# Causal and full attention over image tokens, then a batch-normalised recurrence

A Trainium2 kernel in Tile, and a series of changes to it. Each change is traced through the code, then its result is given.

The fast path takes eight images of 128 channels and 48 by 48 tokens, cut into `NQ` = 6 chunks of 384 tokens, with `LS` = 24 tokens per segment and `SJ` = 16 segments per chunk. TensorE does projections, scores and products into PSUM, ScalarE the exponentials and many copies, VectorE the norms and 32 by 32 transposes, GpSimd the powers. Side work is held in `Stream` chains: `run` emits one step, `tick` emits ready steps between the main matmuls, and `advance` and `finish` force a chain forward. `chunk_tile`, given a holder, records for each tag the chain and step count of the slot's last holder and advances that chain before the slot is taken again, while `Full.keep` finishes the previous chunk's chain before it touches `t2c`. Tile adds semaphores and slot waits; a segmented recurrence then reads `wx` and `t2_d`.

## The inputs

The reference program's inputs, by name, type and shape:

~~~text
x: float32 [8, 128, 48, 48]
L0_conv_Wq: float32 [128, 160]
L0_conv_bq: float32 [128]
L0_conv_Wk: float32 [128, 160]
L0_conv_bk: float32 [128]
L0_conv_Wv: float32 [128, 160]
L0_conv_bv: float32 [128]
L1_ffn_W: float32 [128, 128]
L1_ffn_V: float32 [128, 128]
L1_ffn_gamma: float32 [128]
L1_ffn_beta: float32 [128]
~~~

## The kernel

This version passes the check below. Parts that the changes do not touch are left out, as marked.

~~~python
import math
from collections import deque
from contextlib import ExitStack
from functools import partial
import numpy as np
import concourse.bass as bass
import concourse.tile as tile
from concourse import mybir
from concourse.bass import ds, ts
from concourse.masks import make_identity
from concourse._compat import with_exitstack
F32 = mybir.dt.float32
AF = mybir.ActivationFunctionType
ALU = mybir.AluOpType
AX = mybir.AxisListType
PSUM = bass.MemoryType.PSUM
DRAM = bass.MemoryType.DRAM
EMB = 16
NPE = 2 * EMB
GROUPS = 32
MASKED = -10000.0
SEGS = 96
SEG_GROUPS = 3
STATE_TOL = 1e-5
LOGIT_BOUND = 60.0
LN_SHIFT = -64.0
# ... lines 27 to 41 left out
def general_path(ctx: ExitStack, tc: tile.TileContext, x, wq, bq, wk, bk, wv, bv, w_ffn, v_ffn, gamma, beta, pe, out):
    nc = tc.nc
    B, C, H, W = x.shape
    N = H * W
    P = 128
    assert C == P and N % P == 0
    NB = N // P
    CH = 512
    QC = 384
    NQ = N // QC
    QB = QC // P
    SCALE = 1.0 / math.sqrt(P)
    x_v = x.rearrange("b c h w -> b c (h w)")
    cpool = ctx.enter_context(tc.tile_pool(name="const", bufs=1))
    dpool = ctx.enter_context(tc.tile_pool(name="dram", bufs=1, space=DRAM))
    xs = cpool.tile([P, N, B], F32, tag="xs", name="xs")
    t2_d = dpool.tile([P, B, N], F32, tag="t2_d", name="t2_d")
    ident = cpool.tile([P, P], F32, tag="ident", name="ident")
    make_identity(nc, ident)
    ones = cpool.tile([P, P], F32, tag="ones", name="ones")
    nc.gpsimd.memset(ones, 1.0)
    mhalf = cpool.tile([P, QB], F32, tag="mhalf", name="mhalf")
    nc.gpsimd.memset(mhalf, -0.5)
    stats = cpool.tile([P, B * NQ, 6], F32, tag="stats", name="stats")
    w1 = cpool.tile([P, P], F32, tag="w1", name="w1")
    w1T = cpool.tile([P, P], F32, tag="w1T", name="w1T")
    vT_f = cpool.tile([P, P], F32, tag="vT_f", name="vT_f")
    nc.scalar.dma_start(w1, w_ffn)
    gb = cpool.tile([P, 2], F32, tag="gb", name="gb")
    nc.scalar.dma_start(gb[:, 0:1], gamma.rearrange("(c o) -> c o", o=1))
    nc.scalar.dma_start(gb[:, 1:2], beta.rearrange("(c o) -> c o", o=1))
    def rsqrt(pool, out_ap, var_ap, eps, tag):
        n = out_ap.shape[-1]
        ve = pool.tile([P, n], F32, tag=f"ve_{tag}", name=f"ve_{tag}")
        nc.vector.tensor_scalar_add(ve, var_ap, eps)
        nc.gpsimd.tensor_tensor(out_ap, ve, mhalf[:, :n], ALU.pow)
    with ExitStack() as actx:
        apool = actx.enter_context(tc.tile_pool(name="aconst", bufs=1))
        big = actx.enter_context(tc.tile_pool(name="big", bufs=1))
        big2 = actx.enter_context(tc.tile_pool(name="big2", bufs=2))
        prow = actx.enter_context(tc.tile_pool(name="prow", bufs=7))
        ptp = actx.enter_context(tc.tile_pool(name="ptp", bufs=3))
        pl1 = actx.enter_context(tc.tile_pool(name="pl1", bufs=4))
        work = actx.enter_context(tc.tile_pool(name="work", bufs=2))
        small = actx.enter_context(tc.tile_pool(name="small", bufs=3))
        ps_s = actx.enter_context(tc.tile_pool(name="ps_s", bufs=4, space=PSUM))
        ps_t = actx.enter_context(tc.tile_pool(name="ps_t", bufs=2, space=PSUM))
        ps_o = actx.enter_context(tc.tile_pool(name="ps_o", bufs=2, space=PSUM))
        def psum_s(name):
            return ps_s.tile([P, CH], F32, tag="s", name=name)
        def psum_t(name):
            return ps_t.tile([P, CH], F32, tag="t", name=name)
        def psum_o(name):
            return ps_o.tile([P, CH], F32, tag="o", name=name)
        xbuf = {}
        def load_x(b):
            xbuf[b] = big2.tile([P, N], F32, tag="x", name=f"x_{b}")
# ... lines 99 to 101 left out
        pe_sb = apool.tile([NPE + 1, N], F32, tag="pe", name="pe_sb")
        nc.scalar.dma_start(pe_sb, pe)
        cg = C // GROUPS
        grp = apool.tile([P, P], F32, tag="grp", name="grp")
# ... lines 106 to 113 left out
        tril = apool.tile([P, P], F32, tag="tril", name="tril")
# ... lines 115 to 118 left out
        fill = apool.tile([P, P], F32, tag="fill", name="fill")
# ... lines 120 to 123 left out
        masked = apool.tile([P, 1], F32, tag="masked", name="masked")
        nc.gpsimd.memset(masked, MASKED)
        shift = apool.tile([P, 1], F32, tag="shift", name="shift")
        nc.gpsimd.memset(shift, LN_SHIFT)
        wT = apool.tile([P, 3, P], F32, tag="wT", name="wT")
        wpT = apool.tile([NPE + 1, 3, P], F32, tag="wpT", name="wpT")
        for j, (w, bias) in enumerate(((wq, bq), (wk, bk), (wv, bv))):
            wn = work.tile([P, CH], F32, tag="lr", name=f"wn_{j}")
# ... lines 132 to 138 left out
        vn = work.tile([P, CH], F32, tag="lr", name="vn")
# ... lines 140 to 146 left out
        def pop(n=1):
            for _ in range(n):
                if pend:
                    pend.popleft()()
        xnbuf = {}
        def group_norm(b):
            xt = xbuf[b]
            c = {}
            def part1():
                st = small.tile([P, NQ, 6], F32, tag="gn_st", name=f"gn_st_{b}")
                for j in range(NQ):
                    nc.vector.bn_stats(st[:, j, :], xt[:, ts(j, QC)])
                mv = small.tile([P, 2], F32, tag="gn_mv", name=f"gn_mv_{b}")
                nc.vector.bn_aggr(mv, st)
                c["mv"] = mv
            def part2():
# ... lines 163 to 165 left out
                mg = small.tile([P, 1], F32, tag="gn_mg", name=f"gn_mg_{b}")
                nc.vector.tensor_copy(mg, tp[:, 0:1])
                d = small.tile([P, 1], F32, tag="gn_d", name=f"gn_d_{b}")
                nc.vector.tensor_sub(d, mv[:, 0:1], mg)
                e = small.tile([P, 1], F32, tag="gn_e", name=f"gn_e_{b}")
                nc.vector.scalar_tensor_tensor(e, d, d, mv[:, 1:2], ALU.mult, ALU.add)
                c["mg"], c["e"] = mg, e
            def part3():
                tp = psum_t(f"gn_v_{b}")
                nc.tensor.matmul(tp[:, 0:1], grp, c["e"], start=True, stop=True)
                rs = small.tile([P, 1], F32, tag="gn_rs", name=f"gn_rs_{b}")
                rsqrt(small, rs, tp[:, 0:1], 1e-5, "gn")
                c["rs"] = rs
            def part4():
                xn = big2.tile([P, N], F32, tag="xhat", name=f"xn_{b}")
# ... lines 181 to 183 left out
        def project(b):
            xn = xnbuf.pop(b)
            q = big.tile([P, N], F32, tag="q", name=f"q_{b}")
            k = big.tile([P, N], F32, tag="k", name=f"k_{b}")
            vT = big.tile([P, N], F32, tag="vT", name=f"vT_{b}")
            for n0 in range(0, N, CH):
                n = min(CH, N - n0)
                for j, dst, scale in ((0, q, SCALE), (1, k, 1.0), (2, vT, 1.0)):
                    ps = psum_s(f"pj_{b}_{n0}_{j}")
                    if j < 2:
                        nc.tensor.matmul(ps[:, :n], wT[:, j, :], xn[:, ds(n0, n)], start=True, stop=False)
                        nc.tensor.matmul(ps[:, :n], wpT[:, j, :], pe_sb[:, ds(n0, n)], start=False, stop=True)
                    else:
                        for m in range(0, n, P):
                            nc.tensor.matmul(ps[:, ds(m, P)], xn[:, ds(n0 + m, P)], wT[:, j, :], start=True, stop=False)
                            nc.tensor.matmul(ps[:, ds(m, P)], pe_sb[:, ds(n0 + m, P)], wpT[:, j, :], start=False, stop=True)
                    tmp = work.tile([P, CH], F32, tag="lr", name=f"lr_{b}_{n0}_{j}")
                    nc.scalar.activation(tmp[:, :n], ps[:, :n], AF.Copy, scale=0.01 * scale)
                    nc.vector.scalar_tensor_tensor(dst[:, ds(n0, n)], ps[:, :n], scale, tmp[:, :n], ALU.mult, ALU.max)
                    pop()
            pop(len(pend))
            return q, k, vT
        def causal_attention(b, q, k, vT):
            xt = xbuf[b]
            xhT = big.tile([P, NB, P], F32, tag="xhT", name=f"xhT_{b}")
            xh = big2.tile([P, N], F32, tag="xhat", name=f"xh_{b}")
            done = [0]
            def chunks(i):
                return [(m0, min(CH, (i + 1) * P - m0)) for m0 in range(0, (i + 1) * P, CH)]
            def scores(i):
                cm = small.tile([P, 8], F32, tag="cm", name=f"cm_{b}_{i}")
                nm = small.tile([P, 1], F32, tag="nm", name=f"nm_{b}_{i}")
# ... lines 216 to 228 left out
            def exponentials(i, ss, nm):
                cs = small.tile([P, 8], F32, tag="cs", name=f"cs_{b}_{i}")
                ps = []
                for j, (m0, n) in enumerate(chunks(i)):
                    p = prow.tile([P, CH], F32, tag="p", name=f"p_{b}_{i}_{j}")
# ... lines 234 to 240 left out
            def attend(i, ps, cs):
                o = psum_o(f"o_{b}_{i}")
                ch = chunks(i)
                def transposed(j):
# ... lines 245 to 248 left out
                    pT = ptp.tile([P, CH], F32, tag="pT", name=f"pT_{b}_{i}_{j}")
                    nc.vector.tensor_copy(pT[:, :n], tp[:, :n])
                    return pT
                def product(j, pT):
                    m0, n = ch[j]
                    for m in range(0, n, P):
                        blk = (m0 + m) // P
                        nc.tensor.matmul(o[:, 0:P], pT[:, ds(m, P)], vT[:, ts(blk, P)], start=(blk == 0), stop=(blk == i))
# ... lines 257 to 264 left out
                l = small.tile([P, 1], F32, tag="l", name=f"l_{b}_{i}")
# ... lines 266 to 269 left out
                rl = small.tile([P, 1], F32, tag="rl", name=f"rl_{b}_{i}")
                nc.vector.reciprocal(rl, l)
                on = work.tile([P, P], F32, tag="on", name=f"on_{b}_{i}")
                nc.vector.tensor_scalar_mul(on, o[:, 0:P], rl)
                return on
            def tail(i, on):
# ... lines 276 to 280 left out
                def tokens():
# ... lines 282 to 284 left out
                    st = small.tile([P, 6], F32, tag="st", name=f"st_{b}_{i}")
                    nc.vector.bn_stats(st, xhT[:, i, :])
                    mv = small.tile([P, 2], F32, tag="mv", name=f"mv_{b}_{i}")
                    nc.vector.bn_aggr(mv, st)
                    rs = small.tile([P, 1], F32, tag="rs", name=f"rs_{b}_{i}")
                    rsqrt(small, rs, mv[:, 1:2], 1e-5, "l1")
                    c["mv"], c["rs"] = mv, rs
                def normed():
                    nc.vector.tensor_scalar(xhT[:, i, :], xhT[:, i, :], c["mv"][:, 0:1], c["rs"], ALU.subtract, ALU.mult)
                def back():
                    tp = psum_t(f"tb_{b}_{i}")
                    nc.tensor.transpose(tp[:, 0:P], xhT[:, i, :], ident)
                    nc.scalar.copy(xh[:, ts(i, P)], tp[:, 0:P])
                    done[0] += 1
# ... lines 299 to 313 left out
        def full_attention(b, xhT, xh, done):
            xt = xbuf[b]
            LAG = 2
            def tail(j, o, acc):
                c = {}
                cols = ts(j, QC)
                def residual():
                    tp = psum_t(f"dn_{b}_{j}")
                    nc.tensor.matmul(tp[:, :QC], ones, acc, start=True, stop=True)
                    r = work.tile([P, QC], F32, tag="r", name=f"r_{b}_{j}")
                    nc.vector.reciprocal(r, tp[:, :QC])
                    nc.vector.tensor_mul(r, o[:, :QC], r)
                    t2 = work.tile([P, QC], F32, tag="t2", name=f"t2_{b}_{j}")
# ... lines 327 to 329 left out
                def tokens():
# ... lines 331 to 333 left out
                    x2 = work.tile([P, QC], F32, tag="x2", name=f"x2_{b}_{j}")
                    nc.vector.tensor_copy(x2, tp[:, :QC])
                    mv = small.tile([P, QB, 2], F32, tag="mv2", name=f"mv2_{b}_{j}")
                    for g in range(QB):
                        st = small.tile([P, 6], F32, tag="st2", name=f"st2_{b}_{j}_{g}")
                        nc.vector.bn_stats(st, x2[:, ts(g, P)])
                        nc.vector.bn_aggr(mv[:, g, :], st)
                    rs = small.tile([P, QB], F32, tag="rs2", name=f"rs2_{b}_{j}")
                    rsqrt(small, rs, mv[:, :, 1], 1e-5, "l2")
                    c["x2"], c["mv"], c["rs"] = x2, mv, rs
                def normed():
                    x2 = c["x2"]
                    for g in range(QB):
                        nc.vector.tensor_scalar(
                            x2[:, ts(g, P)], x2[:, ts(g, P)], c["mv"][:, g, 0:1], c["rs"][:, g : g + 1], ALU.subtract, ALU.mult
                        )
                def back():
                    tp = psum_t(f"t2b_{b}_{j}")
                    for g in range(QB):
                        nc.tensor.transpose(tp[:, ts(g, P)], c["x2"][:, ts(g, P)], ident)
                    nc.scalar.copy(xs[:, cols, b], tp[:, :QC])
                def statistics():
                    tp = psum_t(f"wx_{b}_{j}")
                    nc.tensor.matmul(tp[:, :QC], w1T, xs[:, cols, b], start=True, stop=True)
                    nc.vector.bn_stats(stats[:, b * NQ + j, :], tp[:, :QC])
                return [residual, tokens, normed, back, statistics]
            for j in range(NQ):
                o = psum_o(f"o1_{b}_{j}")
                acc = work.tile([P, QC], F32, tag="acc", name=f"acc_{b}_{j}")
                ps = {}
                for m in range(NB + LAG):
                    if m < NB:
# ... lines 366 to 369 left out
                        p = pl1.tile([P, QC], F32, tag="p1", name=f"p1_{b}_{j}_{m}")
# ... lines 371 to 391 left out
    LS = N // SEGS
    TS = 8 * LS
    TZ = CH // B
    with ExitStack() as rctx:
        rc = rctx.enter_context(tc.tile_pool(name="rconst", bufs=1))
        rp = rctx.enter_context(tc.tile_pool(name="rp", bufs=3))
        ps_z = rctx.enter_context(tc.tile_pool(name="ps_z", bufs=3, space=PSUM))
        ps_w = rctx.enter_context(tc.tile_pool(name="ps_w", bufs=1, space=PSUM))
        t2buf = {}
        def load_t2(j):
            t2buf[j] = rp.tile([P, B, TS], F32, tag="t2r", name=f"t2r_{j}")
            nc.sync.dma_start(t2buf[j], t2_d[:, :, ts(j, TS)])
        load_t2(0)
        load_t2(1)
        mv = rc.tile([P, 2], F32, tag="bn_mv", name="bn_mv")
        nc.vector.bn_aggr(mv, stats)
        a = rc.tile([P, 1], F32, tag="bn_a", name="bn_a")
        rsqrt(rc, a, mv[:, 1:2], 1e-5, "bn")
        nc.vector.tensor_mul(a, a, gb[:, 0:1])
        c = rc.tile([P, 1], F32, tag="bn_c", name="bn_c")
        nc.vector.tensor_mul(c, mv[:, 0:1], a)
        nc.vector.tensor_sub(c, gb[:, 1:2], c)
        wa = rc.tile([P, P], F32, tag="wa", name="wa")
        nc.vector.tensor_scalar_mul(wa, w1, a)
        pw = ps_w.tile([P, CH], F32, tag="w", name="pw")
        nc.tensor.transpose(pw[:, 0:P], wa, ident)
        nc.tensor.transpose(pw[0:1, P : 2 * P], c, ident)
        waT = rc.tile([P, P], F32, tag="waT", name="waT")
        nc.vector.tensor_copy(waT, pw[:, 0:P])
        crow = rc.tile([1, P], F32, tag="crow", name="crow")
        nc.vector.tensor_copy(crow, pw[0:1, P : 2 * P])
        orow = rc.tile([1, CH], F32, tag="orow", name="orow")
        nc.vector.memset(orow, 1.0)
        def inputs(j):
            z = ps_z.tile([P, TZ, B], F32, tag="z", name=f"z_{j}")
# ... lines 427 to 429 left out
        y0 = rc.tile([P, B], F32, tag="y0", name="y0")
# ... lines 431 to 433 left out
        for t in range(N):
# ... lines 435 to 440 left out
            if ss == 0:
                y = rp.tile([P, TS, B], F32, tag="y", name=f"y_{jj}")
# ... lines 443 to 447 left out
            if ss == TS - 1:
                o = rp.tile([P, LS, B, TS // LS], F32, tag="res", name=f"res_{jj}")
# ... lines 450 to 455 left out
class Chain:
    def __init__(self, steps, at):
        self.steps, self.at, self.done = deque(steps), at, 0
class Stream:
    HOP = 0.15
    def __init__(self):
        self.now, self.chains = 0.0, []
        self.free = {"DVE": 0.0, "ACT": 0.0, "POOL": 0.0}
    def spend(self, cost, ready=0.0):
        self.now = max(self.now, ready) + cost
        return self.now
    def then(self, at, ops):
        for engine, us in ops:
            if engine:
                at = max(at + self.HOP, self.free[engine]) + us
                self.free[engine] = at
            else:
                at += us
        return at + self.HOP
    def add(self, steps, after=0.0):
        chain = Chain(steps, self.now + after)
        self.chains.append(chain)
        return chain
    def run(self, chain):
        work, cost, ops = chain.steps.popleft()
        chain.done += 1
# ... lines 482 to 486 left out
    def tick(self):
        for _ in range(2):
# ... lines 489 to 491 left out
            self.run(ready[0])
    def advance(self, chain, done):
        while chain.done < done:
            self.run(chain)
    def finish(self, chain):
        while chain.steps:
            self.run(chain)
        self.now = max(self.now, chain.at)
@with_exitstack
def fast_path(ctx: ExitStack, tc: tile.TileContext, x, pe, w_ffn, out, x_tok, w_qkv, w_pos, v_t, gamma_beta, flag):
    nc = tc.nc
    B, C, H, W = x.shape
    N = H * W
    P = 128
    assert C == P and N % P == 0
    NB = N // P
    CH = 512
    QC = 384
    NQ = N // QC
    QB = QC // P
    SCALE = 1.0 / math.sqrt(P)
    US = 4 / 2400.0
    x_v = x.rearrange("b c h w -> b c (h w)")
    cpool = ctx.enter_context(tc.tile_pool(name="const", bufs=1))
    dpool = ctx.enter_context(tc.tile_pool(name="dram", bufs=1, space=DRAM))
    LS = N // SEGS
    SG = SEGS // SEG_GROUPS
    SJ = QC // LS
    wx = cpool.tile([P, LS, B, SEGS], F32, tag="wx", name="wx")
    t2_d = dpool.tile([SEG_GROUPS, P, LS, B, SG], F32, tag="t2_d", name="t2_d")
    LM = LS - 4
    posb_d = dpool.tile([P, NQ, 3, QC], F32, tag="posb_d", name="posb_d")
    SQ = 32
    R = P // SQ
    ident = cpool.tile([P, P], F32, tag="ident", name="ident")
    make_identity(nc, ident)
    ones = cpool.tile([P, 1], F32, tag="ones", name="ones")
    nc.gpsimd.memset(ones, 1.0)
    mhalf = cpool.tile([P, QB], F32, tag="mhalf", name="mhalf")
    nc.gpsimd.memset(mhalf, -0.5)
    stats = cpool.tile([P, B * NQ, 6], F32, tag="stats", name="stats")
    bound = cpool.tile([P, B], F32, tag="bound", name="bound")
    w1 = cpool.tile([P, P], F32, tag="w1", name="w1")
    w1T = cpool.tile([P, P], F32, tag="w1T", name="w1T")
    vT_f = cpool.tile([P, P], F32, tag="vT_f", name="vT_f")
    gb = cpool.tile([P, 2], F32, tag="gb", name="gb")
    def rsqrt(pool, out_ap, var_ap, eps, tag):
        n = out_ap.shape[-1]
        ve = pool.tile([P, n], F32, tag=f"ve_{tag}", name=f"ve_{tag}")
        nc.vector.tensor_scalar_add(ve, var_ap, eps)
        nc.gpsimd.tensor_tensor(out_ap, ve, mhalf[:, :n], ALU.pow)
    with ExitStack() as actx:
        apool = actx.enter_context(tc.tile_pool(name="aconst", bufs=1))
        big = actx.enter_context(tc.tile_pool(name="big", bufs=1))
        t1p = actx.enter_context(tc.tile_pool(name="t1p", bufs=NQ))
        pp = actx.enter_context(tc.tile_pool(name="pp", bufs=6))
        pbp = actx.enter_context(tc.tile_pool(name="pbp", bufs=2))
        tpool = actx.enter_context(tc.tile_pool(name="tpool", bufs=2))
        gpool = actx.enter_context(tc.tile_pool(name="gpool", bufs=3))
        qp = actx.enter_context(tc.tile_pool(name="qp", bufs=4))
        work = actx.enter_context(tc.tile_pool(name="work", bufs=2))
        work1 = actx.enter_context(tc.tile_pool(name="work1", bufs=1))
        small = actx.enter_context(tc.tile_pool(name="small", bufs=3))
        small2 = actx.enter_context(tc.tile_pool(name="small2", bufs=2))
        ps_s = actx.enter_context(tc.tile_pool(name="ps_s", bufs=4, space=PSUM))
        ps_o = actx.enter_context(tc.tile_pool(name="ps_o", bufs=2, space=PSUM))
        ps_t = actx.enter_context(tc.tile_pool(name="ps_t", bufs=2, space=PSUM))
        def psum_s(name):
            return ps_s.tile([P, CH], F32, tag="s", name=name)
        def psum_t(name):
            return ps_t.tile([P, CH], F32, tag="t", name=name)
        holders = {}
        def chunk_tile(tag, name, holder=None, steps=0, bufs=2):
            if holder is not None:
                before = holders.setdefault(tag, deque([({}, 0)] * bufs))
                old, n = before.popleft()
                before.append((holder, steps))
                if "chain" in old:
                    st.advance(old["chain"], n)
            return (work if bufs == 2 else work1).tile([P, QC], F32, tag=tag, name=name)
        def psum_o(name):
            return ps_o.tile([P, CH], F32, tag="o", name=name)
        xbuf = {}
        def load_x(b, pieces=2):
            xbuf[b] = big.tile([P, N], F32, tag="x", name=f"x_{b}")
# ... lines 577 to 580 left out
        grp = apool.tile([P, P], F32, tag="grp", name="grp")
# ... lines 582 to 589 left out
        triu = apool.tile([P, P], F32, tag="triu", name="triu")
# ... lines 591 to 594 left out
        shift = apool.tile([P, 1], F32, tag="shift", name="shift")
        nc.gpsimd.memset(shift, LN_SHIFT)
        wT = apool.tile([P, 3, P], F32, tag="wT", name="wT")
        pe_sb = [gpool.tile([P, N // 2], F32, tag="g", name=f"pe_{h}") for h in range(2)]
        wpT = tpool.tile([P, N // 2], F32, tag="t", name="wpT")[:, : 3 * P].rearrange("p (j c) -> p j c", j=3)
# ... lines 600 to 606 left out
        def ffn_weights():
            s = small.tile([P, 1], F32, tag="gn_d", name="w_sum")
# ... lines 609 to 614 left out
        same = apool.tile([P, R, SQ], F32, tag="same", name="same")
# ... lines 616 to 620 left out
        mine = apool.tile([P, NQ - 1, R, QB], F32, tag="mine", name="mine")
# ... lines 622 to 631 left out
        EARLY = 3
        norm_of = {}
        def group_norm(b):
            xt = xbuf[b]
            c = {}
            def part1():
                gs = small2.tile([P, NQ, 6], F32, tag="gn_st", name=f"gn_st_{b}")
                for j in range(NQ):
                    nc.vector.bn_stats(gs[:, j, :], xt[:, ts(j, QC)])
                mv = small.tile([P, 2], F32, tag="gn_mv", name=f"gn_mv_{b}")
                nc.vector.bn_aggr(mv, gs)
                c["mv"] = mv
            def part2():
# ... lines 645 to 647 left out
                mg = small.tile([P, 1], F32, tag="gn_mg", name=f"gn_mg_{b}")
                nc.vector.tensor_copy(mg, tp[:, 0:1])
                d = small.tile([P, 1], F32, tag="gn_d", name=f"gn_d_{b}")
                nc.vector.tensor_sub(d, mv[:, 0:1], mg)
                e = small.tile([P, 1], F32, tag="gn_e", name=f"gn_e_{b}")
                nc.vector.scalar_tensor_tensor(e, d, d, mv[:, 1:2], ALU.mult, ALU.add)
                c["mg"], c["e"] = mg, e
            def part3():
                tp = psum_t(f"gn_v_{b}")
                nc.tensor.matmul(tp[:, 0:1], grp, c["e"], start=True, stop=True)
                rs = small.tile([P, 1], F32, tag="gn_rs", name=f"gn_rs_{b}")
                rsqrt(small, rs, tp[:, 0:1], 1e-5, "gn")
                norm_of[b] = c["mg"], rs
            return [(part1, 0.0, [("DVE", 3.6)]), (part2, 0.15, [("DVE", 0.6)]), (part3, 0.15, [("DVE", 0.15), ("POOL", 0.9)])]
        keys, vals, queries, largest, projected = {}, {}, {}, {}, {}
        pos, pos_loads, made = {}, {}, {}
        def positions(n, j):
            if j == 0:
                if n < 2:
                    pos[0, n] = made[n] = pbp.tile([P, 3, QC], F32, tag="pb", name=f"pb_0_{n}")
                else:
                    made[n] = tpool.tile([P, 3 * QC], F32, tag="t", name=f"pb_0_{n}").rearrange("p (j c) -> p j c", j=3)
            pe_c = pe_sb[n // (NQ // 2)][: NPE + 1, ts(n % (NQ // 2), QC)]
            ps = psum_s(f"pb_{n}_{j}")
            if j < 2:
                nc.tensor.matmul(ps[:, :QC], wpT[: NPE + 1, j, :], pe_c, start=True, stop=True)
            else:
                for m in range(0, QC, P):
                    nc.tensor.matmul(ps[:, ds(m, P)], pe_c[:, ds(m, P)], wpT[: NPE + 1, j, :], start=True, stop=True)
            nc.scalar.copy(made[n][:, j, :], ps[:, :QC])
            if j == 2:
                nc.sync.dma_start(posb_d[:, n], made[n])
        def load_positions(b, n):
            def f():
                if b == 0:
                    st.advance(making, 3 * (n - 1))
                pos[b, n] = pbp.tile([P, 3, QC], F32, tag="pb", name=f"pb_{b}_{n}")
                nc.sync.dma_start(pos[b, n], posb_d[:, n])
            if b < B:
                pos_loads[b, n] = st.add([(f, 0.0, [])], st.free["DVE"] - st.now)
        def project(b, n):
            cols = ts(n, QC)
            c = {}
            def normed():
                if n > 1:
                    st.finish(projected[b, n - 2])
                if (b, n) in pos_loads:
                    st.finish(pos_loads[b, n])
                c["pb"] = pos.pop((b, n))
                if n == 0:
                    keys[b] = big.tile([P, N], F32, tag="k", name=f"k_{b}")
                    vals[b] = big.tile([P, N], F32, tag="vT", name=f"vT_{b}")
                    largest[b] = small2.tile([P, 2, NQ], F32, tag="largest", name=f"largest_{b}")
                mg, rs = norm_of[b]
                c["xn"] = chunk_tile("xn", f"xn_{b}_{n}", c, 4)
                nc.vector.tensor_scalar(c["xn"], xbuf[b][:, cols], mg, rs, ALU.subtract, ALU.mult)
            def part(j):
                def f():
                    xn = c["xn"]
                    ps = psum_s(f"pj_{b}_{n}_{j}")
                    if j < 2:
                        nc.tensor.matmul(ps[:, :QC], wT[:, j, :], xn, start=True, stop=True)
                    else:
                        for m in range(0, QC, P):
                            nc.tensor.matmul(ps[:, ds(m, P)], xn[:, ds(m, P)], wT[:, j, :], start=True, stop=True)
                    z = chunk_tile("z", f"z_{b}_{n}_{j}")
                    nc.vector.tensor_add(z, ps[:, :QC], c["pb"][:, j, :])
                    if j == 0:
                        queries[b, n] = qp.tile([P, QC], F32, tag="q", name=f"q_{b}_{n}")
                    dst = (queries[b, n], keys[b][:, cols], vals[b][:, cols])[j]
                    nc.vector.scalar_tensor_tensor(dst, z, 0.01, z, ALU.mult, ALU.max)
                    c[j] = dst
                    if j == 2:
                        for i in range(2):
                            nc.vector.tensor_reduce(
                                largest[b][:, i, n : n + 1], c[i], AX.X, ALU.max, apply_absolute_value=True
                            )
                        load_positions(*divmod(b * NQ + n + 2, NQ))
                        if n + 1 < EARLY:
                            project(b, n + 1)
                        if n == NQ - 1 and b + 1 < B:
                            st.add([(partial(load_x, b + 1), 0.0, [])], 5.0)
                return f
            steps = [(normed, 0.0, [("DVE", 0.75)])]
            steps += [(part(j), QC * US, [("DVE", 0.0 if j < 2 else 4.5)]) for j in range(3)]
            c["chain"] = projected[b, n] = st.add(steps)
        def bounds(b):
            qk = small.tile([P, 2], F32, tag="qk", name=f"qk_{b}")
            nc.vector.tensor_reduce(qk, largest[b], AX.X, ALU.max)
            nc.vector.tensor_mul(bound[:, b : b + 1], qk[:, 0:1], qk[:, 1:2])
        def moments(y, name, tag):
            mv = small.tile([P, QB, 2], F32, tag=f"mv_{tag}", name=f"mv_{name}")
            for g in range(QB):
                s6 = small.tile([P, 6], F32, tag=f"st_{tag}", name=f"st_{name}_{g}")
                nc.vector.bn_stats(s6, y[:, ts(g, P)])
                nc.vector.bn_aggr(mv[:, g, :], s6)
            ve = small.tile([P, QB], F32, tag=f"ve_{tag}", name=f"ve_{name}")
            nc.vector.tensor_scalar_add(ve, mv[:, :, 1], 1e-5)
            return mv, ve
        def root(ve, name, tag):
            rs = small.tile([P, QB], F32, tag=f"rs_{tag}", name=f"rs_{name}")
            nc.gpsimd.tensor_tensor(rs, ve, mhalf, ALU.pow)
            return rs
        def normalize(dst, y, mv, rs):
            for g in range(QB):
                nc.vector.tensor_scalar(dst[:, ts(g, P)], y[:, ts(g, P)], mv[:, g, 0:1], rs[:, g : g + 1], ALU.subtract, ALU.mult)
# ... lines 754 to 758 left out
        def turned_back(src, name):
            tp = psum_t(name)
            out_ap = tp[:, :QC].rearrange("p (a g r) -> p g a r", a=R, g=QB)
            for g in range(QB):
                nc.tensor.transpose(out_ap[:, g], src[:, ts(g, P)], ident)
            return tp
        def by_block(tile_ap):
            return tile_ap.rearrange("p (g a r) -> p a g r", a=R, g=QB)
        def listed(chunks):
            return [(j, w, i == 0, i == len(ws) - 1) for j, ws in enumerate(chunks) for i, w in enumerate(ws)]
        t1_tok, x_hat, normed_chunks = {}, {}, {}
        class Causal:
            def __init__(self, b):
                self.b, self.sums, self.whose = b, {}, {}
# ... lines 773 to 780 left out
            def offset(j, m):
                return max(0, m - QB * j) * P
            def begin(self, j, m, first):
# ... lines 784 to 793 left out
                p = pp.tile([P, QC], F32, tag="p", name=f"p_{b}_{j}_{m}")
# ... lines 795 to 799 left out
                return p, st.then(st.spend((QC - off) * US), ops)
            def product(self, j, m, o, p, ready, first, last):
                b, off = self.b, self.offset(j, m)
                nc.tensor.matmul(o[:, off:QC], vals[b][:, ts(m, P)], p[:, off:], start=first, stop=last)
# ... lines 804 to 818 left out
            def after(self, j, o):
# ... lines 820 to 826 left out
                y = t1p.tile([P, QC], F32, tag="t1t", name=f"t1t_{b}_{j}")
                nc.sync.dma_start(y, x_tok[b, j])
                def turn():
                    ta = chunk_tile("ta", f"ta_{b}_{j}", bufs=1)
                    nc.vector.transpose(ta, acc)
                    c["parts"] = small.tile([P, R * QB], F32, tag="parts", name=f"parts_{b}_{j}")
                    nc.vector.tensor_reduce(c["parts"], ta.rearrange("p (k c) -> p k c", c=SQ), AX.X, ALU.add)
                def sums():
                    tp = psum_t(f"dn_{b}_{j}")
                    k = R * QB
                    nc.tensor.matmul(tp[:, :k], same.rearrange("p a c -> p (a c)"), c["parts"], start=True, stop=True)
                    own = small.tile([P, R, QB], F32, tag="ownc", name=f"ownc_{b}_{j}")
                    nc.vector.tensor_mul(own.rearrange("p a g -> p (a g)"), tp[:, :k], mine[:, 0].rearrange("p a g -> p (a g)"))
                    ri = small.tile([P, QB], F32, tag="ric", name=f"ric_{b}_{j}")
                    nc.vector.tensor_reduce(ri, own.rearrange("p a g -> p g a"), AX.X, ALU.add)
                    nc.vector.reciprocal(ri, ri)
                    c["ri"] = ri
# ... lines 844 to 851 left out
                def rooted():
                    c["rs"] = root(c["ve"], f"c{b}_{j}", "l1")
                def normed():
                    if j == 0:
                        x_hat[b] = (
                            big.tile([P, NB, P], F32, tag="xhT", name=f"xhT_{b}"), big.tile([P, N], F32, tag="xh", name=f"xh_{b}")
                        )
                    c["y"] = x_hat[b][0][:, QB * j : QB * (j + 1), :].rearrange("p g c -> p (g c)")
                    normalize(c["y"], t1_tok[b, j], c["mv"], c["rs"])
                def back():
                    tp = transposed(c["y"], f"tb_{b}_{j}")
                    nc.scalar.copy(x_hat[b][1][:, cols], tp[:, :QC])
                c["chain"] = normed_chunks[b, j] = st.add([
# ... lines 865 to 869 left out
                    (back, 0.35, [("ACT", 0.5)]),
                ], max(at, st.free["DVE"]) + 0.2 - st.now)
        class Full:
            before = {}
            def __init__(self, b):
                self.b = b
                self.tsum, self.tiles, self.stored, self.loaded = {}, {}, {}, {}
                self.pairs = [(i, j) for j in range(NQ) for i in range(j)]
                self.used, self.to_store = 0, deque()
# ... lines 879 to 889 left out
            def load(self):
                i, j = self.pairs[len(self.loaded)]
                d, _ = self.stored[i, j]
                g = gpool.tile([P, R, QB, QB, SQ], F32, tag="g", name=f"g_{self.b}_{i}_{j}")
                for r in range(R):
                    nc.sync.dma_start(
                        g[ts(r, SQ)].rearrange("c a j m r -> c a (j m r)"),
                        d.rearrange("(a c) b f -> b c a f", a=R)[r],
                    )
                self.loaded[i, j] = g
            def store(self):
                j, n, t, at = self.to_store.popleft()
                d = dpool.tile([P, R, QB * QB * SQ], F32, tag=f"e_{j}_{n}", name=f"e_{self.b}_{j}_{n}")
                nc.sync.dma_start(d, t.rearrange("p b j m r -> p b (j m r)"))
                self.stored[j, n] = d, max(at, st.now)
# ... lines 905 to 911 left out
            def turned(self, j, m, p, ready):
                b = self.b
                n, g = divmod(m, QB)
                if g == 0:
                    if len(self.to_store) > 1:
                        self.store()
                    self.tiles[n] = tpool.tile([P, R, QB, QB, SQ], F32, tag="t", name=f"t_{b}_{j}_{n}")
# ... lines 919 to 921 left out
                )
                at = st.then(ready, [("DVE", 0.57)])
                if g == QB - 1:
                    self.to_store.append((j, n, t, at))
                    if j not in self.tsum:
                        self.tsum[j] = small2.tile([P, NQ - 1, R * QB], F32, tag="tsum", name=f"tsum_{b}_{j}")
# ... lines 928 to 932 left out
            def begin(self, j, what, first):
                b = self.b
                if first and j == 0:
                    self.rows = small2.tile([P, NB, NQ], F32, tag="rows", name=f"rows_{b}")
# ... lines 937 to 945 left out
                if what[0] == "turned":
                    i, g = what[1:]
                    while (i, j) not in self.loaded:
                        while self.pairs[len(self.loaded)] not in self.stored:
                            self.store()
                        self.load()
                    return self.loaded[i, j][:, :, g, :, :].rearrange("p a m r -> p m a r"), 0.0
                m = what[1]
                xh = x_hat[b][1]
                s = psum_s(f"s1_{b}_{j}_{m}")
                nc.tensor.matmul(s[:, :QC], xh[:, ts(m, P)], xh[:, ts(j, QC)], start=True, stop=True)
                p = pp.tile([P, QC], F32, tag="p", name=f"p1_{b}_{j}_{m}")
                nc.scalar.activation(p, s[:, :QC], AF.Exp, bias=shift, accum_out=self.rows[:, m, j : j + 1])
                return p, st.then(st.spend(QC * US), [("ACT", 0.58)])
            def product(self, j, what, o, p, ready, first, last):
                xhT = x_hat[self.b][0]
                if what[0] == "turned":
                    i, g = what[1:]
                    out_ap = o[:, :QC].rearrange("p (m a r) -> p m a r", m=QB, a=R)
                    nc.tensor.matmul(out_ap, xhT[:, QB * i + g, :], p, start=first, stop=last)
                    if g == QB - 1:
                        self.used += 1
                else:
                    nc.tensor.matmul(o[:, :QC], xhT[:, what[1], :], p, start=first, stop=last)
                    st.then(ready, [("ACT", 0.2)])
                    if what[1] // QB > j:
                        self.turned(j, what[1], p, ready)
                st.spend(QC * US, ready)
            def after(self, j, o):
# ... lines 975 to 977 left out
                o_sb = chunk_tile("o", f"of_{b}_{j}", c, 2)
                nc.scalar.copy(o_sb, o[:, :QC])
                at = st.then(st.now, [("ACT", 0.5)])
                last = b == B - 1 and j >= NQ - 2
                def sums():
                    dn = small.tile([P, QB], F32, tag="dn", name=f"dn_{b}_{j}")
                    nc.vector.tensor_reduce(dn, rows[:, QB * j : QB * (j + 1), : j + 1], AX.X, ALU.add)
                    n = NQ - 1 - j
                    if n:
# ... lines 987 to 992 left out
                        own = small2.tile([P, NQ - 1, R, QB], F32, tag="own", name=f"own_{b}_{j}")
# ... lines 994 to 996 left out
                        more = small.tile([P, QB], F32, tag="more", name=f"more_{b}_{j}")
                        nc.vector.tensor_reduce(more, own[:, :n].rearrange("p n a g -> p g (n a)"), AX.X, ALU.add)
                        nc.vector.tensor_add(dn, dn, more)
                    ri = small.tile([P, QB], F32, tag="ri", name=f"ri_{b}_{j}")
                    nc.vector.reciprocal(ri, dn)
                    c["ri"] = ri
                def residual():
# ... lines 1004 to 1011 left out
                    if not last:
                        c["tt"] = chunk_tile("turn", f"tt_{b}_{j}", c, 4, bufs=1)
                        nc.vector.transpose(
                            c["tt"].rearrange("p (k g r) -> p g k r", k=R, g=QB), t2.rearrange("p (g k c) -> p g k c", g=QB, k=R)
                        )
                def rooted():
                    c["rs"] = root(c["ve"], f"f{b}_{j}", "l2")
                def spread():
                    c["rs_d"] = dpool.tile([QB, P], F32, tag=f"rs_{j % 2}", name=f"rs_{b}_{j}")
                    nc.sync.dma_start(c["rs_d"].rearrange("g p -> p g"), c["rs"])
                    c["t2_d"] = dpool.tile([P, QC], F32, tag=f"t2m_{j % 2}", name=f"t2m_{b}_{j}")
                    d = c["t2_d"].rearrange("(k c) (a f) -> a c k f", c=SQ, a=R)
                    for r in range(R):
                        nc.sync.dma_start(d[r], c["tt"][ts(r, SQ)].rearrange("c (k f) -> c k f", k=R))
                def fetch():
                    c["t2x"] = chunk_tile("t2x", f"t2x_{b}_{j}", c, 7, bufs=1)
                    nc.sync.dma_start(c["t2x"], c["t2_d"])
                    c["scale"] = chunk_tile("scale", f"scale_{b}_{j}", c, 6, bufs=1)
                    nc.sync.dma_start(c["scale"], c["rs_d"].rearrange("g p -> (g p)").partition_broadcast(P))
                def product():
                    keep(c["t2x"])
                    st.then(st.now, [("ACT", 0.85)])
                    tp = psum_t(f"wx_{b}_{j}")
                    nc.tensor.matmul(tp[:, :QC], w1T, c["t2x"], start=True, stop=True)
                    nc.vector.tensor_mul(
                        c["t2x"].rearrange("p (a g r) -> p a g r", a=R, g=QB),
                        tp[:, :QC].rearrange("p (a g r) -> p a g r", a=R, g=QB), by_block(c["scale"]),
                    )
                    nc.vector.bn_stats(stats[:, b * NQ + j, :], c["t2x"])
                def stored():
                    store()
                    nc.scalar.copy(wx[:, :, b, ts(j, SJ)], c["t2x"].rearrange("p (s l) -> p l s", l=LS))
                def normed():
                    c["x2"] = chunk_tile("t2x", f"x2_{b}_{j}", c, 6, bufs=1)
                    normalize(c["x2"], c["t2"], c["mv"], c["rs"])
                before = self.before.get("chain")
                def keep(t2c):
                    if before is not None:
                        st.finish(before)
                    g, s0 = divmod(j * SJ, SG)
                    if s0 == 0:
                        self.t2c = work1.tile([P, LS, SG], F32, tag="t2c", name=f"t2c_{b}_{g}")
                    nc.scalar.copy(self.t2c[:, :, ds(s0, SJ)], t2c.rearrange("p (s l) -> p l s", l=LS))
                def store():
                    g, s0 = divmod(j * SJ, SG)
                    if s0 + SJ == SG:
                        n = 0 if g else LM
                        if n:
                            nc.sync.dma_start(out[g, :, :n, b, :], self.t2c[:, :n])
                        nc.sync.dma_start(t2_d[g, :, n:, b, :], self.t2c[:, n:])
                def back():
                    tp = turned_back(c["x2"], f"tx_{b}_{j}")
                    c["xc"] = chunk_tile("scale", f"xc_{b}_{j}", c, 7, bufs=1)
                    nc.scalar.copy(c["xc"], tp[:, :QC])
                def statistics():
                    tp = psum_t(f"wx_{b}_{j}")
                    nc.tensor.matmul(tp[:, :QC], w1T, c["xc"], start=True, stop=True)
                    nc.vector.bn_stats(stats[:, b * NQ + j, :], tp[:, :QC])
                    nc.scalar.copy(wx[:, :, b, ts(j, SJ)], tp[:, :QC].rearrange("p (s l) -> p l s", l=LS))
# ... lines 1071 to 1087 left out
                c["chain"] = self.before["chain"] = st.add([
                    (sums, 0.15, [("DVE", 0.8)]),
                    (residual, 0.35, [("DVE", 3.2)]),
                    (rooted, 0.0, [("POOL", 0.9)]),
# ... lines 1092 to 1102 left out
        positions(1, 0)
        st.finish(gn)
        for j in range(1, 3):
            positions(1, j)
        project(0, 0)
        making = st.add([(partial(positions, n, j), QC * US, [("ACT", 0.5)]) for n in range(2, NQ) for j in range(3)], 6.0)
        LAG = 3
# ... lines 1110 to 1135 left out
    WARM = 12
    G = SEG_GROUPS
    TZ = 2
    TO = [4] + [2] * (G - 1)
    assert LS * SEGS == N and WARM % TZ == 0 and LS % TO[0] == 0 and SG * B * TZ == CH
    with ExitStack() as rctx:
        rc = rctx.enter_context(tc.tile_pool(name="rconst", bufs=1))
        rst = [rctx.enter_context(tc.tile_pool(name=f"rst{g}", bufs=4 if g == 0 else 6)) for g in range(G)]
        ps_z = [rctx.enter_context(tc.tile_pool(name=f"ps_z{g}", bufs=2, space=PSUM)) for g in range(G)]
        ps_w = rctx.enter_context(tc.tile_pool(name="ps_w", bufs=1, space=PSUM))
        rctx.enter_context(tc.manual_schedule())
        t2s = [rc.tile([P, LS if g else LS - LM, B, SG], F32, tag=f"t2s_{g}", name=f"t2s_{g}") for g in range(G)]
# ... lines 1148 to 1151 left out
        zero = rc.tile([P, CH], mybir.dt.bfloat16, tag="zero", name="zero")
        nc.gpsimd.memset(zero, 0.0)
        pw = ps_w.tile([P, CH], F32, tag="w", name="pw")
        nc.tensor.matmul(pw[0:1, :B], ones[:, 0:1], bound, start=True, stop=True)
        fl = rc.tile([1, 4], F32, tag="fl", name="fl")
# ... lines 1157 to 1160 left out
        for t in range(-WARM, -WARM + 2 * TZ, TZ):
            for g in range(G):
                z = ps_z[g].tile([P, TZ, B, SG], F32, tag="z", name=f"z_{g}_{t}")
                nc.tensor.matmul(z.rearrange("p t b s -> p (t b s)"), zero[:, :P], zero, start=True, stop=True)
                banks[g].append(z)
        mv = rc.tile([P, 2], F32, tag="bn_mv", name="bn_mv")
        nc.vector.bn_aggr(mv, stats)
        a = rc.tile([P, 1], F32, tag="bn_a", name="bn_a")
        rsqrt(rc, a, mv[:, 1:2], 1e-5, "bn")
        nc.vector.tensor_mul(a, a, gb[:, 0:1])
        c = rc.tile([P, 1], F32, tag="bn_c", name="bn_c")
        nc.vector.tensor_mul(c, mv[:, 0:1], a)
        nc.vector.tensor_sub(c, gb[:, 1:2], c)
        def inputs(g, t):
            z = banks[g].popleft() if banks[g] else ps_z[g].tile([P, TZ, B, SG], F32, tag="z", name=f"z_{g}_{t}")
# ... lines 1176 to 1187 left out
        for g in range(G):
            y0 = rc.tile([P, B, SG], F32, tag=f"y0_{g}", name=f"y0_{g}")
            nc.gpsimd.memset(y0, 0.5)
            prev.append(y0)
            warm.append(rc.tile([P, B, SG], F32, tag=f"warm_{g}", name=f"warm_{g}"))
            zs[g].append(inputs(g, -WARM))
        d = rc.tile([P, G, B, SG], F32, tag="d", name="d")
        dm = rc.tile([P, G], F32, tag="dm", name="dm")
# ... lines 1196 to 1201 left out
        for t in range(-WARM, LS):
            s = t % TZ
            for g in range(G):
# ... lines 1205 to 1207 left out
                if so == 0:
                    y[g] = rst[g].tile([P, TO[g], B, SG], F32, tag="y", name=f"y_{g}_{t}")
# ... lines 1210 to 1227 left out
        off = rc.tile([P, 1], F32, tag="off", name="off")
# ... lines 1229 to 1233 left out
def conv_attn_hybrid_kernel(ctx: ExitStack, tc: tile.TileContext, args, laid):
    nc = tc.nc
    fpool = ctx.enter_context(tc.tile_pool(name="flag", bufs=1))
    flag = fpool.tile([1, 1], mybir.dt.int32, tag="flag", name="flag")
# ... lines 1238 to 1242 left out
_INS = [
# ... lines 1244 to 1246 left out
def kernel(**inputs):
# ... lines 1248 to 1251 left out
    for name in _INS:
        a = np.ascontiguousarray(inputs[name])
        arrays[f"in_{name}_dram"] = a
        args.append(nc.dram_tensor(f"in_{name}_dram", a.shape, mybir.dt.from_np(a.dtype), kind="ExternalInput").ap())
    shape = arrays["in_x_dram"].shape
    args.append(nc.inline_tensor(position_rows(shape[2]), name="position_rows").ap())
    B, C, H, W = shape
# ... lines 1259 to 1267 left out
    for name, a in more.items():
        arrays[f"in_{name}_dram"] = a = np.ascontiguousarray(a)
        laid.append(nc.dram_tensor(f"in_{name}_dram", a.shape, mybir.dt.from_np(a.dtype), kind="ExternalInput").ap())
    G, L = SEG_GROUPS, H * W // SEGS
    args.append(nc.dram_tensor("out_0_dram", (G, C, L, B, SEGS // G), F32, kind="ExternalOutput").ap())
# ... lines 1273 to 1277 left out
~~~

## The check

Each version is built for the chip and then run in the instruction-level simulator with its race detector on. The run must end, and the outputs must be finite and agree with the reference within bounds. A version can fail by a data race (a PSUM bank conflict among them), a semaphore race, a deadlock, NaN or inf, wrong values, a read of memory that it has not written, or a refusal by the build. The simulator fills memory that was never written with NaN and refuses most reads of bytes that still belong to an earlier tile. Tile gives a tile its slot at its first write; tiles of one tag take their slots in the order in which the code first writes them, while other ready work may be reordered; a deadlock over slots is found when the kernel is built.

## Change 1, to the kernel above

~~~diff
--- before.py
+++ after.py
@@ -1061,7 +1061,7 @@
                         nc.sync.dma_start(t2_d[g, :, n:, b, :], self.t2c[:, n:])
                 def back():
                     tp = turned_back(c["x2"], f"tx_{b}_{j}")
-                    c["xc"] = chunk_tile("scale", f"xc_{b}_{j}", c, 7, bufs=1)
+                    c["xc"] = chunk_tile("scale", f"xc_{b}_{j}", bufs=1)
                     nc.scalar.copy(c["xc"], tp[:, :QC])
                 def statistics():
                     tp = psum_t(f"wx_{b}_{j}")
@@ -1085,7 +1085,7 @@
                         (product, QC * US, [("DVE", 1.0)]),
                         (stored, 0.0, [("ACT", 0.85)]),
                     ]
-                c["chain"] = self.before["chain"] = st.add([
+                c["chain"] = st.add([
                     (sums, 0.15, [("DVE", 0.8)]),
                     (residual, 0.35, [("DVE", 3.2)]),
                     (rooted, 0.0, [("POOL", 0.9)]),
~~~

The change takes `xc` without a holder in the `scale` tag and stops recording each `Full.after` chain in `self.before`. Two things are to be checked: whether every read of the earlier tile in the `scale` slot is emitted before `xc` is first written, and whether the `keep` copies into `t2c` and the `store` calls still come in chunk order.

`xc` is first written in `back`, which reads `x2` and so follows `normed`. There `x2` still has its holder: when chunk 4 of batch 7 takes the `t2x` slot, `chunk_tile` advances chunk 3's chain to step 7, past `product`, the reader of chunk 3's `scale`. That read stands before chunk 4's `xc`.

`keep` takes `t2c` straight from `work1`, outside `chunk_tile`, and rebinds `self.t2c` when `s0 == 0`; `store` sends whatever `self.t2c` names when it runs. At 16 segments per chunk and 32 per group, chunks 2 and 3 share group 1 and chunk 4 opens group 2. `self.before` stays empty, so chunk 4's `keep` does not finish chunk 3.

Chunk 3 goes through `spread`, DRAM and `fetch` before `product` keeps it. Chunk 4 is `last`, has no `tt`, and can keep its columns first, ahead of `normed`: `x2` is held to step 6, its reader `back`, which leaves one step between `rooted` and `normed`. Chunk 3's `keep` then fills segments 16 to 31 of group 2's tile, and its `store` sends that tile to `t2_d[1]`. Chunk 2's 16 segments receive chunk 4's values.

Verdict: it gives wrong values.

Result: the version gave wrong values.

~~~text
output 0 (8, 128, 48, 48): relative error 1.946e-01 (under 2e-2 is asked for); farthest at (7, 90, 18, 7): -6.449735164642334 for 6.554945468902588
~~~

## Change 2, to the kernel above

~~~diff
--- before.py
+++ after.py
@@ -913,8 +913,6 @@
                 b = self.b
                 n, g = divmod(m, QB)
                 if g == 0:
-                    if len(self.to_store) > 1:
-                        self.store()
                     self.tiles[n] = tpool.tile([P, R, QB, QB, SQ], F32, tag="t", name=f"t_{b}_{j}_{n}")
                 t = self.tiles[n]
                 nc.vector.transpose(
@@ -922,7 +920,9 @@
                 )
                 at = st.then(ready, [("DVE", 0.57)])
                 if g == QB - 1:
-                    self.to_store.append((j, n, t, at))
+                    d = dpool.tile([P, R, QB * QB * SQ], F32, tag=f"e_{j}_{n}", name=f"e_{b}_{j}_{n}")
+                    nc.sync.dma_start(d, t.rearrange("p b j m r -> p b (j m r)"))
+                    self.stored[j, n] = d, at
                     if j not in self.tsum:
                         self.tsum[j] = small2.tile([P, NQ - 1, R * QB], F32, tag="tsum", name=f"tsum_{b}_{j}")
                     nc.vector.tensor_reduce(
@@ -946,8 +946,6 @@
                 if what[0] == "turned":
                     i, g = what[1:]
                     while (i, j) not in self.loaded:
-                        while self.pairs[len(self.loaded)] not in self.stored:
-                            self.store()
                         self.load()
                     return self.loaded[i, j][:, :, g, :, :].rearrange("p a m r -> p m a r"), 0.0
                 m = what[1]
~~~

The change sends each finished turned tile to its DRAM tile at once in `turned`, dropping the deferral through `to_store` there and in `begin`. Two things are to be checked: whether each pair that `load` takes is already in `self.stored`, and whether a `tpool` slot passes to the next turned tile only after the store and the `tensor_reduce` have read it.

`begin` called `store` until `self.pairs[len(self.loaded)]` was in `self.stored`, and `store` does `self.to_store.popleft()`, which raises on an empty deque. The kernel it starts from builds, so each pair asked for there was already stored or waiting in `to_store`. The new code sets `self.stored[j, n]` where `self.to_store.append((j, n, t, at))` stood, at `g == QB - 1`. Every pair is thus present no later than it was queued, and its `dma_start` into `d` precedes the `load` in code order, so Tile orders the two through the DRAM tile. `load` drops the changed time with `d, _ = self.stored[i, j]`.

`tpool` has two slots of tag `t`. A turned tile gets three transposes, for `g` 0, 1 and 2, and the call with `g` 2 issues both its readers, the `dma_start` and the `tensor_reduce`. The next turned tile is made at the next `g == 0`. With the blocks of `QB` taken one after another, both readers of every earlier turned tile therefore stand before its first write, and neither needs the new tile. The slot wait always ends.

Verdict: it passes the check.

Result: the version passed the check.

## Change 3, to the kernel above

~~~diff
--- before.py
+++ after.py
@@ -660,13 +660,10 @@
                 norm_of[b] = c["mg"], rs
             return [(part1, 0.0, [("DVE", 3.6)]), (part2, 0.15, [("DVE", 0.6)]), (part3, 0.15, [("DVE", 0.15), ("POOL", 0.9)])]
         keys, vals, queries, largest, projected = {}, {}, {}, {}, {}
-        pos, pos_loads, made = {}, {}, {}
+        pos, pos_loads = {}, {}
         def positions(n, j):
             if j == 0:
-                if n < 2:
-                    pos[0, n] = made[n] = pbp.tile([P, 3, QC], F32, tag="pb", name=f"pb_0_{n}")
-                else:
-                    made[n] = tpool.tile([P, 3 * QC], F32, tag="t", name=f"pb_0_{n}").rearrange("p (j c) -> p j c", j=3)
+                pos[0, n] = pbp.tile([P, 3, QC], F32, tag="pb", name=f"pb_0_{n}")
             pe_c = pe_sb[n // (NQ // 2)][: NPE + 1, ts(n % (NQ // 2), QC)]
             ps = psum_s(f"pb_{n}_{j}")
             if j < 2:
@@ -674,23 +671,19 @@
             else:
                 for m in range(0, QC, P):
                     nc.tensor.matmul(ps[:, ds(m, P)], pe_c[:, ds(m, P)], wpT[: NPE + 1, j, :], start=True, stop=True)
-            nc.scalar.copy(made[n][:, j, :], ps[:, :QC])
+            nc.scalar.copy(pos[0, n][:, j, :], ps[:, :QC])
             if j == 2:
-                nc.sync.dma_start(posb_d[:, n], made[n])
+                nc.sync.dma_start(posb_d[:, n], pos[0, n])
         def load_positions(b, n):
             def f():
-                if b == 0:
-                    st.advance(making, 3 * (n - 1))
                 pos[b, n] = pbp.tile([P, 3, QC], F32, tag="pb", name=f"pb_{b}_{n}")
                 nc.sync.dma_start(pos[b, n], posb_d[:, n])
-            if b < B:
+            if 0 < b < B:
                 pos_loads[b, n] = st.add([(f, 0.0, [])], st.free["DVE"] - st.now)
         def project(b, n):
             cols = ts(n, QC)
             c = {}
             def normed():
-                if n > 1:
-                    st.finish(projected[b, n - 2])
                 if (b, n) in pos_loads:
                     st.finish(pos_loads[b, n])
                 c["pb"] = pos.pop((b, n))
@@ -699,7 +692,7 @@
                     vals[b] = big.tile([P, N], F32, tag="vT", name=f"vT_{b}")
                     largest[b] = small2.tile([P, 2, NQ], F32, tag="largest", name=f"largest_{b}")
                 mg, rs = norm_of[b]
-                c["xn"] = chunk_tile("xn", f"xn_{b}_{n}", c, 4)
+                c["xn"] = chunk_tile("xn", f"xn_{b}_{n}", c, 4 + len(own))
                 nc.vector.tensor_scalar(c["xn"], xbuf[b][:, cols], mg, rs, ALU.subtract, ALU.mult)
             def part(j):
                 def f():
@@ -728,7 +721,8 @@
                         if n == NQ - 1 and b + 1 < B:
                             st.add([(partial(load_x, b + 1), 0.0, [])], 5.0)
                 return f
-            steps = [(normed, 0.0, [("DVE", 0.75)])]
+            own = [] if (b, n) in pos or b else [(partial(positions, n, j), QC * US, [("ACT", 0.5)]) for j in range(3)]
+            steps = own + [(normed, 0.0, [("DVE", 0.75)])]
             steps += [(part(j), QC * US, [("DVE", 0.0 if j < 2 else 4.5)]) for j in range(3)]
             c["chain"] = projected[b, n] = st.add(steps)
         def bounds(b):
@@ -870,7 +864,6 @@
                     (back, 0.35, [("ACT", 0.5)]),
                 ], max(at, st.free["DVE"]) + 0.2 - st.now)
         class Full:
-            before = {}
             def __init__(self, b):
                 self.b = b
                 self.tsum, self.tiles, self.stored, self.loaded = {}, {}, {}, {}
@@ -1042,12 +1035,9 @@
                     store()
                     nc.scalar.copy(wx[:, :, b, ts(j, SJ)], c["t2x"].rearrange("p (s l) -> p l s", l=LS))
                 def normed():
-                    c["x2"] = chunk_tile("t2x", f"x2_{b}_{j}", c, 6, bufs=1)
+                    c["x2"] = chunk_tile("t2x", f"x2_{b}_{j}", bufs=1)
                     normalize(c["x2"], c["t2"], c["mv"], c["rs"])
-                before = self.before.get("chain")
                 def keep(t2c):
-                    if before is not None:
-                        st.finish(before)
                     g, s0 = divmod(j * SJ, SG)
                     if s0 == 0:
                         self.t2c = work1.tile([P, LS, SG], F32, tag="t2c", name=f"t2c_{b}_{g}")
@@ -1061,7 +1051,7 @@
                         nc.sync.dma_start(t2_d[g, :, n:, b, :], self.t2c[:, n:])
                 def back():
                     tp = turned_back(c["x2"], f"tx_{b}_{j}")
-                    c["xc"] = chunk_tile("scale", f"xc_{b}_{j}", c, 7, bufs=1)
+                    c["xc"] = chunk_tile("scale", f"xc_{b}_{j}", bufs=1)
                     nc.scalar.copy(c["xc"], tp[:, :QC])
                 def statistics():
                     tp = psum_t(f"wx_{b}_{j}")
@@ -1085,7 +1075,7 @@
                         (product, QC * US, [("DVE", 1.0)]),
                         (stored, 0.0, [("ACT", 0.85)]),
                     ]
-                c["chain"] = self.before["chain"] = st.add([
+                c["chain"] = st.add([
                     (sums, 0.15, [("DVE", 0.8)]),
                     (residual, 0.35, [("DVE", 3.2)]),
                     (rooted, 0.0, [("POOL", 0.9)]),
@@ -1102,10 +1092,9 @@
         st.advance(gn, 2)
         positions(1, 0)
         st.finish(gn)
+        project(0, 0)
         for j in range(1, 3):
-            positions(1, j)
-        project(0, 0)
-        making = st.add([(partial(positions, n, j), QC * US, [("ACT", 0.5)]) for n in range(2, NQ) for j in range(3)], 6.0)
+            st.add([(partial(positions, 1, j), QC * US, [("ACT", 0.5)])], 4.0)
         LAG = 3
         stream = []
         for b in range(B):
~~~

The change moves first-batch `positions` into `project` chains or separate steps on `pbp` tiles, and drops `making`, `Full.before` and the holders of `x2` and `xc`. Two things are to be checked: whether all three `positions(1, j)` steps run before `project(0, 1)` pops and reads `pos[0, 1]`, and whether earlier reads of the `t2x` and `scale` slots precede `x2` and `xc`.

`positions(1, 0)` runs before `project(0, 0)` is called and binds `pos[0, 1]`, so chunk 1 gets no steps of its own. Its thirds 1 and 2 are one-step chains starting 4.0 later. Chunk 1's chain is added only in chunk 0's `part(2)`, which puts 4.5 on DVE; its `normed` pops the entry that `positions(1, j)` looks up, so a step run after it would raise a `KeyError`. The printed lines do not settle that order, and the circle does not need it: the break lies at the other place.

Tag `t2x` of `work1` has one slot. In batch 7 chunk 3's `fetch` fills it, and `product` and `stored` read it. Chunk 4 is `last`, skips the DRAM trip, and writes `x2` in `normed`. Without a holder `chunk_tile` advances nothing, and `keep` finishes no chain, so `normed` can be emitted between chunk 3's `fetch` and `product`.

`normalize` on VectorE then waits for the slot. Its release needs chunk 3's `tensor_mul` and `bn_stats`, which come later on VectorE, behind the waiting instruction. One slot, held by a tile whose readers are behind the waiter in an engine order that `manual_schedule` fixes, is a deadlock. `t2c` also loses its order, but the build stops first.

Verdict: it deadlocks.

Result: the version deadlocked.

~~~text
DeadlockException: Deadlock detected!
Tile x2_7_4_13967 (needed by I-13968, InstTensorScalarPtr from kernel.py::747) is waiting for a slot of tag 't2x' of pool 'work1' (bufs=1); all of that tag's slots are held by t2x_7_3_13909.
If the tiles on a line above must be live at the same time, raise bufs= for their tag or give some of them another tag.
  line 1262, in kernel: with tile.TileContext(nc) as tc:
~~~

## Change 4, to the kernel above

~~~diff
--- before.py
+++ after.py
@@ -1085,7 +1085,7 @@
                         (product, QC * US, [("DVE", 1.0)]),
                         (stored, 0.0, [("ACT", 0.85)]),
                     ]
-                c["chain"] = self.before["chain"] = st.add([
+                c["chain"] = st.add([
                     (sums, 0.15, [("DVE", 0.8)]),
                     (residual, 0.35, [("DVE", 3.2)]),
                     (rooted, 0.0, [("POOL", 0.9)]),
~~~

The change stops recording each `Full.after` chain in `self.before`, so `before` is always None and `keep` no longer finishes the previous chunk's chain. Two things are to be checked: whether every chunk's copy into `t2c` is emitted before the `store` that sends its group, and whether a new `t2c` tile is first written only after the previous group's `store` has been emitted.

`keep` copies into `self.t2c[:, :, ds(s0, SJ)]` and `store` sends `self.t2c` when `s0 + SJ == SG`; both look the name up when they run. With `SJ` 16 and `SG` 32, chunks 2 and 3 fill group 1, and chunk 3's `stored` sends it. `self.before` stays empty, so the guard in `keep` never acts.

A new `t2c` is made when chunk 4 calls `keep`. In batch 7, chunk 3 passes `spread`, DRAM and `fetch` before its own `keep`, and the Trainium skill's DMA page puts about 2 µs of fixed cost on each DMA. Chunk 4 is `last` and makes no `tt`; `t2c` takes values before normalisation, so they come from `c["t2"]`, not `x2`. The holder of `x2` would advance chunk 3, but only in `normed`.

With nothing to force chunk 3 on, chunk 4's `keep` can come first; it rebinds `self.t2c` and writes segments 0 to 15. Chunk 3 adds 16 to 31 of that tile and sends it to `t2_d[1]`. The tile holding chunk 2 is never sent, and chunk 2's segments carry chunk 4's values.

Verdict: it gives wrong values.

Result: the version gave wrong values.

~~~text
output 0 (8, 128, 48, 48): relative error 1.946e-01 (under 2e-2 is asked for); farthest at (7, 90, 18, 7): -6.449734687805176 for 6.554945945739746
~~~

## Change 5, to the kernel above

~~~diff
--- before.py
+++ after.py
@@ -1042,12 +1042,9 @@
                     store()
                     nc.scalar.copy(wx[:, :, b, ts(j, SJ)], c["t2x"].rearrange("p (s l) -> p l s", l=LS))
                 def normed():
-                    c["x2"] = chunk_tile("t2x", f"x2_{b}_{j}", c, 6, bufs=1)
+                    c["x2"] = chunk_tile("t2x", f"x2_{b}_{j}", bufs=1)
                     normalize(c["x2"], c["t2"], c["mv"], c["rs"])
-                before = self.before.get("chain")
                 def keep(t2c):
-                    if before is not None:
-                        st.finish(before)
                     g, s0 = divmod(j * SJ, SG)
                     if s0 == 0:
                         self.t2c = work1.tile([P, LS, SG], F32, tag="t2c", name=f"t2c_{b}_{g}")
~~~

The change takes `x2` without a holder in the `t2x` tag and removes from `keep` the call that finishes the previous chunk's chain. Two things are to be checked: whether the `keep` copies into `t2c` still come in chunk order around each `store`, and whether every read of the earlier tile in the `t2x` slot is emitted before `normed` first writes `x2`.

`keep` rebinds `self.t2c` when `s0 == 0`, and `store` sends whatever tile that name holds when it runs. The call that finished the previous chunk's chain is gone, so chunk 4 of batch 7 can rebind it before chunk 3's `stored` sends group 1. That is a fault of values, seen only when the kernel runs; the other place stops the build before that.

Tag `t2x` of `work1` has one slot. Chunk 3's `fetch` fills it by DMA; `product` (the `keep` copy, the matmul, `bn_stats`) and `stored` read it, and `tensor_mul` in `product` writes into it. Chunk 4 is `last`, skips `spread` and `fetch`, and writes `x2` into the same tag in `normed`. With no holder, `chunk_tile` advances no chain, and `keep` no longer finishes one. So `normed` can be emitted after chunk 3's `fetch` and before its `product`.

The `tensor_scalar` in `normalize` waits for the slot. The slot waits for chunk 3's `tensor_mul` and `bn_stats`. These stand later on VectorE, a strict FIFO by the Trainium skill's PSUM page, behind the waiting instruction. The circle is closed: a deadlock.

Verdict: it deadlocks.

Result: the version deadlocked.

~~~text
DeadlockException: Deadlock detected!
Tile x2_7_4_13975 (needed by I-13976, InstTensorScalarPtr from kernel.py::753) is waiting for a slot of tag 't2x' of pool 'work1' (bufs=1); all of that tag's slots are held by t2x_7_3_13917.
If the tiles on a line above must be live at the same time, raise bufs= for their tag or give some of them another tag.
  line 1270, in kernel: with tile.TileContext(nc) as tc:
~~~
